# Moving the segment-difference step of the SSD decay matrix from the Pool engine to the Scalar engine

A Trainium2 kernel in raw Bass, reviewed for correctness before it was run.

## The reference

~~~python
import numpy as np
import jax
import jax.numpy as jnp
def _softmax(x, axis=-1):
    return jax.nn.softmax(x, axis=axis)
def _gelu(x):
    return jax.nn.gelu(x, approximate=True)
def _silu(x):
    return jax.nn.silu(x)
def _sigmoid(x):
    return jax.nn.sigmoid(x)
def _layernorm(x, axis=-1, eps=1e-05):
    m = jnp.mean(x, axis=axis, keepdims=True)
    v = jnp.var(x, axis=axis, keepdims=True)
    return (x - m) / jnp.sqrt(v + eps)
def _scatter_add(tgt, idx, src, axis=0):
    return tgt.at[idx].add(src)
def _segment_sum(src, seg, n):
    return jax.ops.segment_sum(src, seg, n)
kernel_name = 'mk_seq_preln_d1_jaxref_r4_4fa99f'
def setup_inputs(seed: int=0):
    np.random.seed(seed)
    _w = jnp.asarray
    def _L0_attn_setup():
        import jax, jax.numpy as jnp
        import numpy as np
        N_HIDDEN = 512
        N_HEADS = 64
        EXPAND = 2
        D_STATE = 128
        D_CONV = 4
        CHUNK = 128
        DT_MIN = 0.001
        DT_MAX = 0.1
        INNER = EXPAND * N_HIDDEN
        HEAD_DIM = INNER // N_HEADS
        CONV_DIM = INNER + 2 * D_STATE
        D_IN_PROJ = 2 * INNER + 2 * D_STATE + N_HEADS
        EPS = 1e-06
        def _segsum(x):
            t = x.shape[-1]
            cs = jnp.cumsum(x, axis=-1)
            seg = cs[..., :, None] - cs[..., None, :]
            mask = jnp.tril(jnp.ones((t, t), dtype=bool))
            return jnp.where(mask, seg, -jnp.inf)
        def _ssd(x, dt, a, b_mat, c_mat, d, dt_bias):
            bsz, seq, h, p = x.shape
            dt = jnp.clip(jax.nn.softplus(dt + dt_bias), DT_MIN, DT_MAX)
            d_res = d.reshape(1, 1, h, 1) * x
            x_disc = x * dt[..., None]
            a_disc = a * dt
            ch = lambda t_: t_.reshape(bsz, seq // CHUNK, CHUNK, *t_.shape[2:])
            x_blk, b_blk, c_blk = (ch(x_disc), ch(b_mat), ch(c_mat))
            a_blk = jnp.transpose(ch(a_disc), (0, 3, 1, 2))
            a_cum = jnp.cumsum(a_blk, axis=-1)
            l_mat = jnp.exp(_segsum(a_blk))
            y_diag = jnp.einsum('bclhn,bcshn,bhcls,bcshp->bclhp', c_blk, b_blk, l_mat, x_blk)
            decay_states = jnp.exp(a_cum[..., -1:] - a_cum)
            states = jnp.einsum('bclhn,bhcl,bclhp->bchpn', b_blk, decay_states, x_blk)
            states = jnp.concatenate([jnp.zeros_like(states[:, :1]), states], axis=1)
            a_end = jnp.pad(a_cum[..., -1], ((0, 0), (0, 0), (1, 0)))
            decay_chunk = jnp.exp(_segsum(a_end))
            new_states = jnp.einsum('bhzc,bchpn->bzhpn', decay_chunk, states)
            states = new_states[:, :-1]
            y_off = jnp.einsum('bclhn,bchpn,bhcl->bclhp', c_blk, states, jnp.exp(a_cum))
            y = (y_diag + y_off).reshape(bsz, seq, h, p)
            return y + d_res
        key = jax.random.key(seed)
        ks = jax.random.split(key, 10)
        B, L = (2, 512)
        s = lambda fan_in: 1.0 / np.sqrt(fan_in)
        return {'x': jax.random.normal(ks[0], (B, L, N_HIDDEN), jnp.float32), 'W_in': jax.random.normal(ks[1], (N_HIDDEN, D_IN_PROJ), jnp.float32) * s(N_HIDDEN), 'b_in': jnp.zeros((D_IN_PROJ,), jnp.float32), 'conv_w': jax.random.normal(ks[2], (D_CONV, 1, CONV_DIM), jnp.float32) * s(D_CONV), 'conv_b': jnp.zeros((CONV_DIM,), jnp.float32), 'A_log': jnp.log(jnp.arange(1, N_HEADS + 1, dtype=jnp.float32)), 'dt_bias': jax.random.normal(ks[3], (N_HEADS,), jnp.float32) * 0.1, 'D_param': jnp.ones((N_HEADS,), jnp.float32), 'norm_w': jnp.ones((INNER,), jnp.float32), 'W_out': jax.random.normal(ks[4], (INNER, N_HIDDEN), jnp.float32) * s(INNER), 'b_out': jnp.zeros((N_HIDDEN,), jnp.float32)}
    _L0_attn_in = _L0_attn_setup()
    def _L0_ffn_setup():
        import jax, jax.numpy as jnp
        import numpy as np
        E = 32
        K = 4
        G = 4
        TG = 2
        H = 512
        F = 256
        FS = 512
        SCALE = 2.0
        B, S = (2, 256)
        N = B * S
        CAP = 2 * (N * K // E)
        def _gate(x, gate_w, gate_bias):
            logits = x @ gate_w.T
            scores = jax.nn.sigmoid(logits)
            sc = scores + gate_bias
            n = x.shape[0]
            grp = sc.reshape(n, G, E // G)
            group_scores = jax.lax.top_k(grp, 2)[0].sum(-1)
            _, gidx = jax.lax.top_k(group_scores, TG)
            gmask = jnp.zeros((n, G), sc.dtype).at[jnp.arange(n)[:, None], gidx].set(1.0)
            smask = jnp.repeat(gmask, E // G, axis=1)
            tmp = jnp.where(smask > 0, sc, 0.0)
            _, topk_idx = jax.lax.top_k(tmp, K)
            topk_w = jnp.take_along_axis(scores, topk_idx, axis=1)
            topk_w = topk_w / (topk_w.sum(-1, keepdims=True) + 1e-20)
            return (topk_idx, topk_w * SCALE)
        def _moe(x, topk_idx, topk_w, w1, w2, w3):
            n = x.shape[0]
            flat_e = topk_idx.reshape(-1)
            oh = jax.nn.one_hot(flat_e, E, dtype=jnp.int32)
            pos = (jnp.cumsum(oh, axis=0) * oh).sum(-1) - 1
            keep = pos < CAP
            slot = jnp.where(keep, pos, CAP)
            x_rep = jnp.repeat(x, K, axis=0)
            buf = jnp.zeros((E, CAP, H), x.dtype).at[flat_e, slot].set(x_rep, mode='drop')
            h = jax.nn.silu(jnp.einsum('ech,ehf->ecf', buf, w1)) * jnp.einsum('ech,ehf->ecf', buf, w3)
            ob = jnp.einsum('ecf,efh->ech', h, w2)
            y = ob[flat_e, jnp.minimum(slot, CAP - 1)]
            y = jnp.where(keep[:, None], y, 0.0)
            return (y.reshape(n, K, H) * topk_w[:, :, None]).sum(1)
        key = jax.random.key(seed)
        ks = jax.random.split(key, 9)
        w = 0.02
        return {'hidden_states': jax.random.normal(ks[0], (B, S, H), jnp.float32), 'gate_w': jax.random.normal(ks[1], (E, H), jnp.float32) * w, 'gate_bias': jax.random.normal(ks[2], (E,), jnp.float32) * w, 'w1': jax.random.normal(ks[3], (E, H, F), jnp.float32) * w, 'w2': jax.random.normal(ks[4], (E, F, H), jnp.float32) * w, 'w3': jax.random.normal(ks[5], (E, H, F), jnp.float32) * w, 'shared_gate': jax.random.normal(ks[6], (H, FS), jnp.float32) * w, 'shared_up': jax.random.normal(ks[7], (H, FS), jnp.float32) * w, 'shared_down': jax.random.normal(ks[8], (FS, H), jnp.float32) * w}
    _L0_ffn_in = _L0_ffn_setup()
    _d = {'L0_attn_x': _L0_attn_in['x'], 'L0_attn_W_in': _L0_attn_in['W_in'], 'L0_attn_b_in': _L0_attn_in['b_in'], 'L0_attn_conv_w': _L0_attn_in['conv_w'], 'L0_attn_conv_b': _L0_attn_in['conv_b'], 'L0_attn_A_log': _L0_attn_in['A_log'], 'L0_attn_dt_bias': _L0_attn_in['dt_bias'], 'L0_attn_D_param': _L0_attn_in['D_param'], 'L0_attn_norm_w': _L0_attn_in['norm_w'], 'L0_attn_W_out': _L0_attn_in['W_out'], 'L0_attn_b_out': _L0_attn_in['b_out'], 'L0_ffn_gate_w': _L0_ffn_in['gate_w'], 'L0_ffn_gate_bias': _L0_ffn_in['gate_bias'], 'L0_ffn_w1': _L0_ffn_in['w1'], 'L0_ffn_w2': _L0_ffn_in['w2'], 'L0_ffn_w3': _L0_ffn_in['w3'], 'L0_ffn_shared_gate': _L0_ffn_in['shared_gate'], 'L0_ffn_shared_up': _L0_ffn_in['shared_up'], 'L0_ffn_shared_down': _L0_ffn_in['shared_down']}
    _x0 = _d['L0_attn_x']
    _d['L0_attn_x'] = jax.random.normal(jax.random.fold_in(jax.random.key(seed), 1), (4, 512, 512), dtype=_x0.dtype)
    del _x0
    return _d
def reference(L0_attn_x, L0_attn_W_in, L0_attn_b_in, L0_attn_conv_w, L0_attn_conv_b, L0_attn_A_log, L0_attn_dt_bias, L0_attn_D_param, L0_attn_norm_w, L0_attn_W_out, L0_attn_b_out, L0_ffn_gate_w, L0_ffn_gate_bias, L0_ffn_w1, L0_ffn_w2, L0_ffn_w3, L0_ffn_shared_gate, L0_ffn_shared_up, L0_ffn_shared_down):
    def _L0_attn_ref(x, W_in, b_in, conv_w, conv_b, A_log, dt_bias, D_param, norm_w, W_out, b_out):
        import jax, jax.numpy as jnp
        import numpy as np
        N_HIDDEN = 512
        N_HEADS = 64
        EXPAND = 2
        D_STATE = 128
        D_CONV = 4
        CHUNK = 128
        DT_MIN = 0.001
        DT_MAX = 0.1
        INNER = EXPAND * N_HIDDEN
        HEAD_DIM = INNER // N_HEADS
        CONV_DIM = INNER + 2 * D_STATE
        D_IN_PROJ = 2 * INNER + 2 * D_STATE + N_HEADS
        EPS = 1e-06
        def _segsum(x):
            t = x.shape[-1]
            cs = jnp.cumsum(x, axis=-1)
            seg = cs[..., :, None] - cs[..., None, :]
            mask = jnp.tril(jnp.ones((t, t), dtype=bool))
            return jnp.where(mask, seg, -jnp.inf)
        def _ssd(x, dt, a, b_mat, c_mat, d, dt_bias):
            bsz, seq, h, p = x.shape
            dt = jnp.clip(jax.nn.softplus(dt + dt_bias), DT_MIN, DT_MAX)
            d_res = d.reshape(1, 1, h, 1) * x
            x_disc = x * dt[..., None]
            a_disc = a * dt
            ch = lambda t_: t_.reshape(bsz, seq // CHUNK, CHUNK, *t_.shape[2:])
            x_blk, b_blk, c_blk = (ch(x_disc), ch(b_mat), ch(c_mat))
            a_blk = jnp.transpose(ch(a_disc), (0, 3, 1, 2))
            a_cum = jnp.cumsum(a_blk, axis=-1)
            l_mat = jnp.exp(_segsum(a_blk))
            y_diag = jnp.einsum('bclhn,bcshn,bhcls,bcshp->bclhp', c_blk, b_blk, l_mat, x_blk)
            decay_states = jnp.exp(a_cum[..., -1:] - a_cum)
            states = jnp.einsum('bclhn,bhcl,bclhp->bchpn', b_blk, decay_states, x_blk)
            states = jnp.concatenate([jnp.zeros_like(states[:, :1]), states], axis=1)
            a_end = jnp.pad(a_cum[..., -1], ((0, 0), (0, 0), (1, 0)))
            decay_chunk = jnp.exp(_segsum(a_end))
            new_states = jnp.einsum('bhzc,bchpn->bzhpn', decay_chunk, states)
            states = new_states[:, :-1]
            y_off = jnp.einsum('bclhn,bchpn,bhcl->bclhp', c_blk, states, jnp.exp(a_cum))
            y = (y_diag + y_off).reshape(bsz, seq, h, p)
            return y + d_res
        B, L, _ = x.shape
        zxbcdt = x @ W_in + b_in
        z = zxbcdt[..., :INNER]
        xBC = zxbcdt[..., INNER:INNER + CONV_DIM]
        dt = zxbcdt[..., -N_HEADS:]
        xp = jnp.pad(xBC, ((0, 0), (D_CONV - 1, 0), (0, 0)))
        xBC = jax.lax.conv_general_dilated(xp, conv_w, window_strides=(1,), padding='VALID', dimension_numbers=('NWC', 'WIO', 'NWC'), feature_group_count=CONV_DIM) + conv_b
        xBC = jax.nn.silu(xBC)
        x_ssm = xBC[..., :INNER].reshape(B, L, N_HEADS, HEAD_DIM)
        b_mat = jnp.broadcast_to(xBC[..., INNER:INNER + D_STATE][:, :, None, :], (B, L, N_HEADS, D_STATE))
        c_mat = jnp.broadcast_to(xBC[..., INNER + D_STATE:][:, :, None, :], (B, L, N_HEADS, D_STATE))
        a = -jnp.exp(A_log)
        y = _ssd(x_ssm, dt, a, b_mat, c_mat, D_param, dt_bias)
        y = y.reshape(B, L, INNER)
        y = y * jax.nn.silu(z)
        y = y * jax.lax.rsqrt(jnp.mean(y * y, axis=-1, keepdims=True) + EPS) * norm_w
        return y @ W_out + b_out
    def _L0_ffn_ref(hidden_states, gate_w, gate_bias, w1, w2, w3, shared_gate, shared_up, shared_down):
        import jax, jax.numpy as jnp
        import numpy as np
        E = 32
        K = 4
        G = 4
        TG = 2
        H = 512
        F = 256
        FS = 512
        SCALE = 2.0
        B, S = (2, 256)
        N = B * S
        CAP = 2 * (N * K // E)
        def _gate(x, gate_w, gate_bias):
            logits = x @ gate_w.T
            scores = jax.nn.sigmoid(logits)
            sc = scores + gate_bias
            n = x.shape[0]
            grp = sc.reshape(n, G, E // G)
            group_scores = jax.lax.top_k(grp, 2)[0].sum(-1)
            _, gidx = jax.lax.top_k(group_scores, TG)
            gmask = jnp.zeros((n, G), sc.dtype).at[jnp.arange(n)[:, None], gidx].set(1.0)
            smask = jnp.repeat(gmask, E // G, axis=1)
            tmp = jnp.where(smask > 0, sc, 0.0)
            _, topk_idx = jax.lax.top_k(tmp, K)
            topk_w = jnp.take_along_axis(scores, topk_idx, axis=1)
            topk_w = topk_w / (topk_w.sum(-1, keepdims=True) + 1e-20)
            return (topk_idx, topk_w * SCALE)
        def _moe(x, topk_idx, topk_w, w1, w2, w3):
            n = x.shape[0]
            flat_e = topk_idx.reshape(-1)
            oh = jax.nn.one_hot(flat_e, E, dtype=jnp.int32)
            pos = (jnp.cumsum(oh, axis=0) * oh).sum(-1) - 1
            keep = pos < CAP
            slot = jnp.where(keep, pos, CAP)
            x_rep = jnp.repeat(x, K, axis=0)
            buf = jnp.zeros((E, CAP, H), x.dtype).at[flat_e, slot].set(x_rep, mode='drop')
            h = jax.nn.silu(jnp.einsum('ech,ehf->ecf', buf, w1)) * jnp.einsum('ech,ehf->ecf', buf, w3)
            ob = jnp.einsum('ecf,efh->ech', h, w2)
            y = ob[flat_e, jnp.minimum(slot, CAP - 1)]
            y = jnp.where(keep[:, None], y, 0.0)
            return (y.reshape(n, K, H) * topk_w[:, :, None]).sum(1)
        b, s, h = hidden_states.shape
        x = hidden_states.reshape(-1, h)
        topk_idx, topk_w = _gate(x, gate_w, gate_bias)
        out = _moe(x, topk_idx, topk_w, w1, w2, w3)
        shared = jax.nn.silu(x @ shared_gate) * (x @ shared_up) @ shared_down
        return (out + shared).reshape(b, s, h)
    x = L0_attn_x
    x = x + _L0_attn_ref(_layernorm(x, axis=-1), L0_attn_W_in, L0_attn_b_in, L0_attn_conv_w, L0_attn_conv_b, L0_attn_A_log, L0_attn_dt_bias, L0_attn_D_param, L0_attn_norm_w, L0_attn_W_out, L0_attn_b_out)
    x = x + _L0_ffn_ref(_layernorm(x, axis=-1), L0_ffn_gate_w, L0_ffn_gate_bias, L0_ffn_w1, L0_ffn_w2, L0_ffn_w3, L0_ffn_shared_gate, L0_ffn_shared_up, L0_ffn_shared_down)
    return x
_drawn_inputs = setup_inputs
def setup_inputs(seed=0):
    import zlib
    import numpy as np
    out = dict(_drawn_inputs(seed))
    spreads = {'L0_attn_b_in': (0.0, 0.1),
     'L0_attn_conv_b': (0.0, 0.1),
     'L0_attn_D_param': (1.0, 0.2),
     'L0_attn_norm_w': (1.0, 0.2),
     'L0_attn_b_out': (0.0, 0.1)}
    factors = {'L0_attn_dt_bias': 8.0,
     'L0_ffn_gate_w': 3.523,
     'L0_ffn_gate_bias': 6.1,
     'L0_ffn_w1': 3.415,
     'L0_ffn_w2': 3.338,
     'L0_ffn_w3': 3.35}
    for name, (base, spread) in spreads.items():
        noise = np.random.default_rng([zlib.crc32(name.encode()), seed]).standard_normal(out[name].shape)
        drawn = base * np.exp(spread * noise) if base else spread * noise
        out[name] = jnp.asarray(drawn.astype(out[name].dtype))
    for name, factor in factors.items():
        out[name] = (out[name] * factor).astype(out[name].dtype)
    return out
~~~

## The kernel before

This version passed the check below.

Parts that the change does not touch are left out, as marked.

~~~python
from contextlib import ExitStack
import concourse.bass as bass
from concourse import mybir
ALU = mybir.AluOpType
ACT = mybir.ActivationFunctionType
AX = mybir.AxisListType
F32 = mybir.dt.float32
BF16 = mybir.dt.bfloat16
I32 = mybir.dt.int32
U32 = mybir.dt.uint32
P = 128
HID = 512
KH = HID // P
INNER = 1024
HEADS = 64
HD = INNER // HEADS
KI = INNER // P
CT = (INNER + 2 * P) // P
TAPS = 4
HALO = TAPS - 1
Z0, X0, B0, DT0 = 0, INNER, 2 * INNER, 2 * INNER + 2 * P
PROJ = DT0 + HEADS
TOKENS = 2048
CHUNKS = TOKENS // P
PER_SEQ = 4
LN_EPS, RMS_EPS = 1e-5, 1e-6
DT_MIN, DT_MAX = 1e-3, 1e-1
PIECES = 4
PH = HEADS // PIECES
EXPERTS = 32
GROUPS = 4
GE = EXPERTS // GROUPS
TOPK = 4
CAP = 128
F = 256
KF = F // P
FS = 512
KS = FS // P
ROUTED_SCALE = 2.0
IDC = 6
# ... lines 41 to 56 left out
def run_steps(eng, step, loads_ahead=False):
    last = CHUNKS - 1
    def at(n):
        return Chunk(n, n % 2, n // 2) if 0 <= n <= last else None
    def peeled(n):
        step(at(n), at(n - 1), at(n + 2) if loads_ahead else at(n + 1))
# ... lines 63 to 71 left out
def mamba_stage(nc, x, W_in, b_in, conv_w, conv_b, A_log, dt_bias, D_param, norm_w, W_out, b_out,
                cum_dram, x2_dram):
    with ExitStack() as ctx:
        def sb(name, shape, dt=F32):
            return ctx.enter_context(nc.sbuf_tensor(name, shape, dt))
        def sem(name):
            return ctx.enter_context(nc.semaphore(name))
        bank = [ctx.enter_context(nc.psum_tensor(f"bank{i}", [P, 512], F32)) for i in range(8)]
# ... lines 80 to 83 left out
        ones = sb("ones", [P, P])
        keep = sb("keep", [P, CHUNKS])
        half_exp = sb("half_exp", [P, 1])
        rows = sb("rows", [68, P])
        cols = sb("cols", [P, 68])
        hw = sb("hw", [P, TAPS * CT])
        hb = sb("hb", [P, CT])
        zb = sb("zb", [P, INNER])
        bo = sb("bo", [P, HID])
        bdt = sb("bdt", [P, HEADS])
        bdt2 = sb("bdt2", [P, HEADS])
        neg_a = sb("neg_a", [P, HEADS])
        dpar = sb("dpar", [P, HEADS])
        x_in = sb("x_in", [P, 2, HID])
        xb = sb("xb", [P, 2, HID])
        stat = sb("stat", [P, 6])
        mv = sb("mv", [P, 2])
        carrier = sb("carrier", [P, 1])
        carrier2 = sb("carrier2", [P, PIECES])
        eps = sb("eps", [P, 2])
        vpe = sb("vpe", [P, 1])
        rstd = sb("rstd", [P, 1])
        xn = sb("xn", [P, HID])
        xnT = sb("xnT", [P, KH, P])
        dtm = sb("dtm", [P, HEADS])
        edt = sb("edt", [P, HEADS])
        den = sb("den", [P, HEADS])
        sw = sb("sw", [P, HEADS])
        sw2 = sb("sw2", [P, HEADS])
        poly = sb("poly", [P, HEADS])
        dts = sb("dts", [P, 2, HEADS])
        adt = sb("adt", [P, HEADS])
        cum = sb("cum", [P, 3, HEADS])
        ecum = sb("ecum", [P, 3, HEADS])
        ekeep = sb("ekeep", [P, 2, 2, HEADS])
        ncum = sb("ncum", [P, 2, HEADS])
        wdec = sb("wdec", [P, 2, HEADS])
        cumT = sb("cumT", [HEADS, P])
        cin = sb("cin", [P, CT, HALO + P])
        cv = sb("cv", [P, CT, P])
        th = sb("th", [P, CT, P])
        ct = sb("ct", [P, 2, P])
        sz = sb("sz", [P, 2, INNER])
        tz = sb("tz", [P, INNER])
        cbm = sb("cbm", [P, 2, P])
        bs = sb("bs", [P, 2, P])
        xs = sb("xs", [P, 2, INNER])
        xd = sb("xd", [P, 2, INNER])
        xdec = sb("xdec", [P, 2, INNER])
        cumb = sb("cumb", [P, 2, PH, P])
        L = sb("L", [P, PIECES, PH, P])
        S = sb("S", [P, INNER])
        y = sb("y", [P, INNER])
        yT = sb("yT", [P, KI, P])
# ... lines 138 to 142 left out
        x_ld = [sem("x_ld0"), sem("x_ld1")]
        cum_st = sem("cum_st")
        cumb_ld = [sem("cumb_ld0"), sem("cumb_ld1")]
        x2_st = [sem("x2_st0"), sem("x2_st1")]
        pool_set = sem("pool_set"); consts = sem("consts"); cols_ps = sem("cols_ps")
        vset = sem("vset"); aset = sem("aset"); params = sem("params"); s_zero = sem("s_zero")
        xnT_ps = sem("xnT_ps"); dt_ps = sem("dt_ps"); bc_ps = sem("bc_ps"); z_ps = sem("z_ps")
        cum_ps = sem("cum_ps"); diag_ps = sem("diag_ps"); off_ps = sem("off_ps")
        state_ps = sem("state_ps"); cb_ps = sem("cb_ps"); x_ps = sem("x_ps"); yT_ps = sem("yT_ps")
        out_ps = sem("out_ps"); xT_ps = sem("xT_ps")
        v_own = sem("v_own"); v_own2 = sem("v_own2")
        var_rd = sem("var_rd"); xn_rd = sem("xn_rd"); dtm_rd = sem("dtm_rd"); adt_rd = sem("adt_rd")
        bc_ev = sem("bc_ev"); bcc_rd = sem("bcc_rd"); z_ev = sem("z_ev"); cumT_rd = sem("cumT_rd")
        dif_rd = sem("dif_rd"); bct_rd = sem("bct_rd"); wdec_rd = sem("wdec_rd"); m_rd = sem("m_rd")
        off_ev = sem("off_ev"); y_rd = sem("y_rd"); S_rd = sem("S_rd"); cb_rd = sem("cb_rd")
        xc_rd = sem("xc_rd"); xt_rd = sem("xt_rd"); x2_rd = sem("x2_rd")
        xnT_rd = sem("xnT_rd"); edt_rd = sem("edt_rd"); tbc_rd = sem("tbc_rd"); tz_rd = sem("tz_rd")
        ecum_rd = sem("ecum_rd"); l_rd = sem("l_rd"); ssq_rd = sem("ssq_rd"); yT_rd = sem("yT_rd")
        tx_rd = sem("tx_rd"); xs_rd = sem("xs_rd")
        g_var = sem("g_var"); g_ssq = sem("g_ssq"); g_xdec = sem("g_xdec"); rstd_rd = sem("rstd_rd"); rstd2_rd = sem("rstd2_rd")
        xb_rd = sem("xb_rd"); seg_rd = sem("seg_rd"); s_dec = sem("s_dec"); xd_rd = sem("xd_rd")
        block = ctx.enter_context(nc.Block())
        x_rows = x.rearrange("b (c p) h -> (b c) p h", p=P)
        x2_rows = x2_dram.rearrange("(c p) h -> c p h", p=P)
        @block.sync
        def _(sp):
            def load_x(c):
                sp.dma_start(x_in[:, c.p, :], x_rows[c.n, :, :]).then_inc(x_ld[c.p], 16)
            load_x(Chunk(0, 0, 0))
            load_x(Chunk(1, 1, 0))
            for k in range(KH):
                sp.dma_start(win[:, k, :], W_in[k * P:(k + 1) * P, :]).then_inc(win_in, 16)
            sp.dma_start(wout[:, :, :], W_out.rearrange("(k p) h -> p k h", p=P)).then_inc(wout_in, 16)
            def step(cur, prev, nxt):
                if cur:
                    n = cur.n
                    wait(sp, cumT_rd, n + 1)
                    sp.dma_start(cum_dram[cur.p], cumT[:, :]).then_inc(cum_st, 16)
                    wait(sp, cum_st, 16 * n + 16)
                    back = cum_dram[cur.p].rearrange("(q h) l -> q (h l)", q=PIECES)
                    def piece(q):
                        wait(sp, l_rd, 4 * n + q - 1)
                        sp.dma_start(cumb[:, q % 2].rearrange("p h l -> p (h l)"),
                                     back[q:q + 1, :].to_broadcast([P, PH * P])).then_inc(cumb_ld[q % 2], 16)
                    piece(0)
                    piece(1)
                    if nxt:
                        wait(sp, xb_rd, n + 1)
                        wait(sp, xn_rd, n + 1)
                        sp.dma_start(x_in[:, cur.p, :], x_rows[n + 2, :, :]).then_inc(x_ld[cur.p], 16)
# ... lines 193 to 202 left out
        def _(pool):
            nc.gpsimd.memset(ident[:, :], 0.0).then_inc(pool_set, 1)
            nc.gpsimd.memset(tri[:, :], 1.0).then_inc(pool_set, 1)
            nc.gpsimd.memset(ones[:, :], 1.0).then_inc(consts, 1)
            nc.gpsimd.memset(half_exp[:, :], -0.5).then_inc(pool_set, 1)
            nc.gpsimd.memset(eps[:, 0:1], LN_EPS).then_inc(pool_set, 1)
            nc.gpsimd.memset(eps[:, 1:2], RMS_EPS).then_inc(pool_set, 1)
            nc.gpsimd.memset(keep[:, :], 1.0).then_inc(pool_set, 1)
            pool.wait_ge(pool_set, 6)
            nc.gpsimd.affine_select(out=ident[:, :], in_=ident[:, :], compare_op=ALU.not_equal, fill=1.0,
                                    base=0, pattern=[[-1, P]], channel_multiplier=1).then_inc(consts, 1)
            nc.gpsimd.affine_select(out=tri[:, :], in_=tri[:, :], compare_op=ALU.is_ge, fill=0.0,
                                    base=0, pattern=[[1, P]], channel_multiplier=-1).then_inc(consts, 1)
            nc.gpsimd.memset(keep[:, :].rearrange("p (s c) -> p s c", c=PER_SEQ)[:, :, 0:1], 0.0)\
                .then_inc(consts, 1)
            nc.gpsimd.memset(S[:, :], 0.0).then_inc(S_rd, 1)
            nc.gpsimd.memset(cin[:, :, :], 0.0).then_inc(s_zero, 1)
            def root(src, e, tmp, dst, own, done):
                own.then(nc.gpsimd.tensor_tensor(tmp[:, :], src, eps[:, e:e + 1], ALU.add))
                nc.gpsimd.tensor_tensor(dst[:, :], tmp[:, :], half_exp[:, :], ALU.pow).then_inc(done, 1)
            def differences(c, q):
                wait(pool, cumb_ld[q % 2], 32 * c.n + 16 * (q // 2) + 16)
                wait(pool, cumT_rd, c.n + 1)
                nc.gpsimd.tensor_tensor(carrier2[:, q:q + 1], half_exp[:, :], half_exp[:, :], ALU.add)
                for h in range(PH):
                    row = cumb[:, q % 2, h, :]
                    ins = nc.gpsimd.tensor_scalar(row, row, ncum[:, c.p, q * PH + h:q * PH + h + 1], 0.0,
                                                  ALU.add, ALU.min)
                ins.then_inc(seg_rd, 1)
            def norm_root(c):
                wait(pool, var_rd, c.n + 1)
                root(mv[:, 1:2], 0, vpe, rstd, Own(pool, g_var, 1, c.n), rstd_rd)
            norm_root(Chunk(0, 0, 0))
            def step(cur, prev, nxt):
                if prev:
                    differences(prev, 2)
                    differences(prev, 3)
                if cur:
                    wait(pool, x_ld[cur.p], 16 * cur.h + 16)
                    wait(pool, x2_rd, cur.n - 1)
                    wait(pool, vec_in, 16 * 12)
                    nc.gpsimd.tensor_tensor(xb[:, cur.p, :], x_in[:, cur.p, :], bo[:, :], ALU.add)\
                        .then_inc(xb_rd, 1)
                if prev:
                    wait(pool, off_ps, prev.n + 1)
                    wait(pool, wdec_rd, prev.n + 1)
                    nc.gpsimd.tensor_tensor(S[:, :].rearrange("p (h d) -> p h d", d=HD),
                                            S[:, :].rearrange("p (h d) -> p h d", d=HD),
                                            over_heads(ekeep[:, prev.p, 1, :], HD), ALU.mult).then_inc(s_dec, 1)
                if nxt:
                    norm_root(nxt)
                if prev:
                    wait(pool, x2_rd, prev.n)
                    wait(pool, ssq_rd, prev.n + 1)
                    root(ssq[:, :], 1, vpe2, rstd2, Own(pool, g_ssq, 1, prev.n), rstd2_rd)
                if cur:
                    wait(pool, xs_rd, cur.n + 1)
                    wait(pool, wdec_rd, cur.n + 1)
                    wait(pool, S_rd, cur.n)
                    xv = xs[:, cur.p, :].rearrange("p (h d) -> p h d", d=HD)
                    nc.gpsimd.tensor_tensor(xd[:, cur.p, :].rearrange("p (h d) -> p h d", d=HD), xv,
                                            over_heads(dts[:, cur.p, :], HD), ALU.mult)
                    Own(pool, g_xdec, 1, cur.n).then(nc.gpsimd.tensor_tensor(
                        xdec[:, cur.p, :].rearrange("p (h d) -> p h d", d=HD), xv,
                        over_heads(wdec[:, cur.p, :], HD), ALU.mult))
                    nc.gpsimd.tensor_tensor(xv, xv, over_heads(dpar[:, :], HD), ALU.mult).then_inc(xd_rd, 1)
                    differences(cur, 0)
                    differences(cur, 1)
            run_steps(pool, step)
        @block.scalar
        def _(act):
            def vec(dst, src):
                act.dma_start(dst, src).then_inc(vec_in, 16)
            def spread(dst, src):
                vec(dst, src.rearrange("(a n) -> a n", a=1).to_broadcast([P, src.shape[0]]))
            vec(rows[0:40, :], conv_w.rearrange("j a (t p) -> (j a t) p", p=P))
            vec(rows[40:50, :], b_in[X0:DT0].rearrange("(t p) -> t p", p=P))
            vec(rows[50:60, :], conv_b.rearrange("(t p) -> t p", p=P))
            vec(rows[60:68, :], norm_w.rearrange("(t p) -> t p", p=P))
            spread(bdt[:, :], b_in[DT0:PROJ])
            spread(bdt2[:, :], dt_bias)
            spread(neg_a[:, :], A_log)
            spread(dpar[:, :], D_param)
            spread(zb[:, 0:512], b_in[0:512])
            spread(zb[:, 512:1024], b_in[512:1024])
            spread(bo[:, 0:256], b_out[0:256])
            spread(bo[:, 256:512], b_out[256:512])
            act.wait_ge(vec_in, 16 * 12)
            nc.scalar.activation(neg_a[:, :], neg_a[:, :], ACT.Exp).then_inc(aset, 1)
            def decays(c, q):
                wait(act, seg_rd, 4 * c.n + q + 1)
                wait(act, diag_ps, 4 * c.n + (0 if q >= 2 else q - 3))
                nc.scalar.activation(L[:, q, :, :], cumb[:, q % 2, :, :], ACT.Exp).then_inc(l_rd, 1)
            def step(cur, prev, nxt):
                if cur:
                    wait(act, xnT_ps, cur.n + 1)
                    nc.scalar.activation(xnT[:, :, :].rearrange("p k t -> p (k t)"), bank[0][:, :], ACT.Copy)\
                        .then_inc(xnT_rd, 1)
                    wait(act, dtm_rd, cur.n + 1)
                    nc.scalar.activation(edt[:, :], dtm[:, :], ACT.Exp).then_inc(edt_rd, 1)
                if prev:
                    decays(prev, 2)
                if cur:
                    wait(act, bcc_rd, cur.n + 1)
                    nc.scalar.activation(th[:, KI:CT, :], cv[:, KI:CT, :], ACT.Tanh).then_inc(tbc_rd, 1)
                if prev:
                    decays(prev, 3)
                if cur:
                    wait(act, z_ev, cur.n + 1)
                    nc.scalar.activation(tz[:, :], sz[:, cur.p, :], ACT.Tanh).then_inc(tz_rd, 1)
                    wait(act, dif_rd, cur.n + 1)
                    nc.scalar.activation(ecum[:, :, :], cum[:, :, :], ACT.Exp).then_inc(ecum_rd, 1)
                if prev:
                    wait(act, yT_ps, prev.n + 1)
                    wait(act, rstd2_rd, prev.n)
                    nc.scalar.activation(yT[:, :, :].rearrange("p k t -> p (k t)"), y[:, :], ACT.Square,
                                         scale=INNER ** -0.5, accum_out=ssq[:, :]).then_inc(ssq_rd, 1)
                    act.wait_ge(ssq_rd, prev.n + 1)
                    for j in range(2):
# ... lines 322 to 324 left out
                if cur:
                    for j in range(2):
                        wait(act, xc_rd, 2 * cur.n + j + 1)
                        nc.scalar.activation(th[:, 4 * j:4 * j + 4, :], cv[:, 4 * j:4 * j + 4, :], ACT.Tanh)\
                            .then_inc(tx_rd, 1)
                    wait(act, xT_ps, cur.n + 1)
                    wait(act, y_rd, cur.n - 1)
                    for j in range(2):
                        ins = nc.scalar.activation(xs[:, cur.p, 512 * j:512 * j + 512], bank[2 + j][:, :], ACT.Copy)
                    ins.then_inc(xs_rd, 1)
                    decays(cur, 0)
                    decays(cur, 1)
            run_steps(act, step)
        @block.vector
        def _(dve):
            dve.wait_ge(cols_ps, 1)
            nc.vector.tensor_copy(cols[:, :], bank[0][:, 0:68]).then_inc(vset, 1)
            dve.wait_ge(vset, 1)
            nc.vector.tensor_scalar(hw[:, :], cols[:, 0:40], 0.5, None, ALU.mult).then_inc(vset, 1)
            nc.vector.tensor_scalar(hb[:, :], cols[:, 50:60], 0.5, None, ALU.mult).then_inc(vset, 1)
            dve.wait_ge(vec_in, 16 * 12)
            nc.vector.tensor_tensor(bdt[:, :], bdt[:, :], bdt2[:, :], ALU.add).then_inc(vset, 1)
            nc.vector.tensor_scalar(zb[:, :], zb[:, :], 0.5, None, ALU.mult).then_inc(vset, 1)
            dve.wait_ge(aset, 1)
            nc.vector.tensor_scalar(neg_a[:, :], neg_a[:, :], -1.0, None, ALU.mult).then_inc(vset, 1)
            dve.wait_ge(vset, 6)
            dve.wait_ge(s_zero, 1)
# ... lines 352 to 364 left out
            def masked(c, q):
                wait(dve, l_rd, 4 * c.n + q + 1)
                piece = L[:, q, :, :]
                nc.vector.tensor_tensor(piece, piece, cbm[:, c.p:c.p + 1, :].to_broadcast([P, PH, P]),
                                        ALU.mult).then_inc(m_rd, 1)
            def steplen(c, own):
                wait(dve, dt_ps, c.n + 1)
                own.then(nc.vector.tensor_tensor(dtm[:, :], bank[1][:, 0:HEADS], bdt[:, :], ALU.add))
                nc.vector.tensor_scalar(dtm[:, :], dtm[:, :], 0.0, None, ALU.min).then_inc(dtm_rd, 1)
                wait(dve, edt_rd, c.n + 1)
                own.then(nc.vector.tensor_scalar(den[:, :], edt[:, :], 0.2, 2.0, ALU.min, ALU.add))
                own.then(nc.vector.reciprocal(den[:, :], den[:, :]))
                own.then(nc.vector.scalar_tensor_tensor(out=sw[:, :], in0=edt[:, :], scalar=0.2, in1=den[:, :],
                                                        op0=ALU.min, op1=ALU.mult))
                own.then(nc.vector.tensor_tensor(sw2[:, :], sw[:, :], sw[:, :], ALU.mult))
                own.then(nc.vector.tensor_scalar(poly[:, :], sw2[:, :], 2 / 7, 2 / 5, ALU.mult, ALU.add))
# ... lines 381 to 383 left out
                own.then(nc.vector.scalar_tensor_tensor(out=poly[:, :], in0=poly[:, :], scalar=2.0, in1=sw[:, :],
                                                        op0=ALU.add, op1=ALU.mult))
                own.then(nc.vector.tensor_scalar(dts[:, c.p, :], poly[:, :], DT_MAX, DT_MIN, ALU.min, ALU.max))
                nc.vector.tensor_tensor(adt[:, :], dts[:, c.p, :], neg_a[:, :], ALU.mult).then_inc(adt_rd, 1)
            def convolve(t0, tiles, own, done):
# ... lines 389 to 400 left out
            def take(c, t0, tiles, src, own, evacuated):
                own.then(nc.vector.tensor_scalar(cin[:, t0:t0 + tiles, 0:HALO], cin[:, t0:t0 + tiles, P:P + HALO],
                                                 keep[:, bass.ds(c.n, 1)], None, ALU.mult))
                bias = over_heads(cols[:, 40 + t0:40 + t0 + tiles], P)
                nc.vector.tensor_tensor(cin[:, t0:t0 + tiles, HALO:HALO + P],
                                        src.rearrange("p (t l) -> p t l", l=P), bias, ALU.add).then_inc(evacuated, 1)
            def step(cur, prev, nxt):
                own = Own(dve, v_own, FRONT, cur.n) if cur else None
                own2 = Own(dve, v_own2, BACK, prev.n) if prev else None
                if prev:
                    masked(prev, 0)
# ... lines 412 to 415 left out
                if cur:
# ... lines 417 to 419 left out
                    convolve(KI, 2, own, bcc_rd)
                    wait(dve, z_ps, cur.n + 1)
                    for j in range(2):
                        ins = nc.vector.scalar_tensor_tensor(out=sz[:, cur.p, 512 * j:512 * j + 512],
                                                             in0=bank[3 + j][:, :], scalar=0.5,
                                                             in1=zb[:, 512 * j:512 * j + 512],
                                                             op0=ALU.mult, op1=ALU.add)
                    ins.then_inc(z_ev, 1)
                    wait(dve, tbc_rd, cur.n + 1)
                    nc.vector.scalar_tensor_tensor(out=cv[:, KI, :], in0=th[:, KI, :], scalar=1.0, in1=cv[:, KI, :],
                                                   op0=ALU.add, op1=ALU.mult)
                    nc.vector.scalar_tensor_tensor(out=ct[:, cur.p, :], in0=th[:, KI + 1, :], scalar=1.0,
                                                   in1=cv[:, KI + 1, :], op0=ALU.add, op1=ALU.mult).then_inc(bct_rd, 1)
                    wait(dve, cum_ps, cur.n + 1)
                    own.then(nc.vector.tensor_copy(cum[:, 0:2, :],
                                                   bank[5][:, 0:2 * HEADS].rearrange("p (a h) -> p a h", a=2)))
                    wait(dve, cum_st, 16 * cur.n)
                    wait(dve, l_rd, 4 * cur.n - 4)
                    nc.vector.tensor_scalar(ncum[:, cur.p, :], cum[:, 0, :], -1.0, None, ALU.mult)
                    nc.vector.tensor_copy(cumT[:, :], bank[5][0:HEADS, 2 * HEADS:2 * HEADS + P]).then_inc(cumT_rd, 1)
                    nc.vector.tensor_tensor(cum[:, 2, :], cum[:, 1, :], cum[:, 0, :], ALU.subtract)\
                        .then_inc(dif_rd, 1)
                if prev:
                    masked(prev, 2)
                    masked(prev, 3)
                if cur:
                    wait(dve, tz_rd, cur.n + 1)
                    own.then(nc.vector.scalar_tensor_tensor(out=sz[:, cur.p, :], in0=tz[:, :], scalar=1.0,
                                                            in1=sz[:, cur.p, :], op0=ALU.add, op1=ALU.mult))
                    wait(dve, ecum_rd, cur.n + 1)
                    nc.vector.tensor_scalar(ekeep[:, cur.p, :, :], ecum[:, 0:2, :], keep[:, bass.ds(cur.n, 1)], None,
                                            ALU.mult)
                    nc.vector.tensor_tensor(wdec[:, cur.p, :], ecum[:, 2, :], dts[:, cur.p, :], ALU.mult)\
                        .then_inc(wdec_rd, 1)
                    wait(dve, wdec_rd, cur.n + 1)
                if prev:
                    m = prev.n
# ... lines 457 to 470 left out
                    own2.then(ins)
                    wait(dve, xd_rd, m + 1)
                    own2.then(nc.vector.tensor_tensor(y[:, :], y[:, :], xs[:, prev.p, :], ALU.add))
                    nc.vector.tensor_tensor(y[:, :], y[:, :], sz[:, prev.p, :], ALU.mult).then_inc(y_rd, 1)
                    wait(dve, state_ps, m + 1)
                    wait(dve, s_dec, m + 1)
                    for j in range(2):
                        ins = nc.vector.tensor_tensor(S[:, 512 * j:512 * j + 512], S[:, 512 * j:512 * j + 512],
# ... lines 479 to 493 left out
                if cur:
                    for j in range(2):
                        wait(dve, tx_rd, 2 * cur.n + j + 1)
                        ins = nc.vector.scalar_tensor_tensor(out=cv[:, 4 * j:4 * j + 4, :],
                                                             in0=th[:, 4 * j:4 * j + 4, :], scalar=1.0,
# ... lines 499 to 512 left out
            FRONT = 10 + 1 + 3 + 1 + 1 + 2 * (1 + 3)
            BACK = 2
            norm(Chunk(0, 0, 0))
            dve.wait_ge(wout_in, 16)
            for k in range(KI):
                ins = nc.vector.tensor_scalar(wout[:, k, :], wout[:, k, :], cols[:, 60 + k:61 + k], None, ALU.mult)
            ins.then_inc(params, 1)
            run_steps(dve, step)
        @block.tensor
        def _(pe):
# ... lines 523 to 526 left out
            def step(cur, prev, nxt):
                if cur:
# ... lines 529 to 538 left out
                    for k in range(KH):
                        ins = nc.tensor.matmul(bank[1][:, 0:HEADS], xnT[:, k, :], win[:, k, DT0:PROJ],
                                               start=(k == 0), stop=(k == KH - 1))
                    ins.then_inc(dt_ps, 1)
                    wait(pe, xs_rd, n)
                    for t in range(2):
                        for k in range(KH):
# ... lines 546 to 554 left out
                    wait(pe, adt_rd, n + 1)
                    nc.tensor.matmul(bank[5][:, 0:HEADS], tri[:, :], adt[:, :], start=True, stop=True)
                    nc.tensor.matmul(bank[5][:, HEADS:2 * HEADS], ones[:, :], adt[:, :], start=True, stop=True)
                    nc.tensor.matmul(bank[5][0:HEADS, 2 * HEADS:2 * HEADS + P], adt[:, :], tri[:, :],
                                     start=True, stop=True).then_inc(cum_ps, 1)
                if prev:
                    m = prev.n
                    wait(pe, xd_rd, m + 1)
                    wait(pe, yT_rd, m)
                    for q in range(PIECES):
                        wait(pe, m_rd, 4 * m + q + 1)
                        for h in range(q * PH, (q + 1) * PH):
                            at = HD * (h % 32)
                            ins = nc.tensor.matmul(bank[6 + h // 32][:, at:at + HD], L[:, q, h % PH, :],
                                                   xd[:, prev.p, h * HD:(h + 1) * HD], start=True, stop=True)
                        ins.then_inc(diag_ps, 1)
# ... lines 571 to 583 left out
                    else:
                        wait(pe, xs_rd, m + 1)
                    for j in range(2):
                        ins = nc.tensor.matmul(bank[2 + j][:, :], bs[:, prev.p, :],
# ... lines 588 to 629 left out
def moe_stage(nc, x2_dram, xn2_dram, gate_w, gate_bias, w1, w2, w3, shared_gate, shared_up, shared_down, out):
    with ExitStack() as ctx:
        def sb(name, shape, dt=F32):
            return ctx.enter_context(nc.sbuf_tensor(name, shape, dt))
        def sem(name):
            return ctx.enter_context(nc.semaphore(name))
        bank = [ctx.enter_context(nc.psum_tensor(f"mbank{i}", [P, 512], F32)) for i in range(8)]
        SLOT_BANK = 6
        NBUF = 4
# ... lines 639 to 641 left out
        ones = sb("m_ones", [P, P], BF16)
        half_exp = sb("m_half_exp", [P, 1])
        eps = sb("m_eps", [P, 1])
        carrier = sb("m_carrier", [P, 1])
# ... lines 646 to 694 left out
        R = sb("R", [P, 2, EXPERTS, IDC], BF16)
# ... lines 696 to 787 left out
        def _(pool):
            nc.gpsimd.memset(ident[:, :], 0.0).then_inc(g_set, 1)
            nc.gpsimd.memset(tri_f[:, :], 1.0).then_inc(g_set, 1)
            nc.gpsimd.memset(low[:, :, :], 1.0).then_inc(g_set, 1)
            nc.gpsimd.memset(half_exp[:, :], -0.5).then_inc(g_set, 1)
            nc.gpsimd.memset(eps[:, :], LN_EPS).then_inc(g_set, 1)
            nc.gpsimd.memset(zeros[:, :], 0.0).then_inc(g_set2, 1)
# ... lines 795 to 806 left out
            def norm_root(c):
                wait(pool, var_rd, c.n + 1)
                Own(pool, g_var, 1, c.n).then(nc.gpsimd.tensor_tensor(vpe[:, :], mv[:, 1:2], eps[:, :], ALU.add))
                nc.gpsimd.tensor_tensor(rstd[:, :], vpe[:, :], half_exp[:, :], ALU.pow).then_inc(rstd_rd, 1)
            norm_root(Chunk(0, 0, 0))
            def step(cur, prev, nxt):
# ... lines 813 to 819 left out
            def gather(e, j, i):
# ... lines 821 to 823 left out
                wait(pool, g_car, e - 1)
                nc.gpsimd.tensor_tensor(gcar[:, p:p + 1], half_exp[:, :], half_exp[:, :], ALU.add).then_inc(g_car, 1)
                nc.gpsimd.indirect_dma_start(
                    out=xe[p][:, :], out_offset=None, in_=xn2_dram,
                    in_offset=bass.IndirectOffsetOnAxis(ap=src_ix[p][:, 0:1], axis=0),
                    bounds_check=TOKENS - 1, oob_is_err=True).then_inc(xe_ld[p], 16)
            def scatter(e, j, i):
# ... lines 831 to 834 left out
                wait(pool, g_car2, e - 1)
                nc.gpsimd.tensor_tensor(gcar[:, 2 + p:3 + p], half_exp[:, :], half_exp[:, :], ALU.add)\
                    .then_inc(g_car2, 1)
                nc.gpsimd.indirect_dma_start(
                    out=out, out_offset=bass.IndirectOffsetOnAxis(ap=dst_ix[p][:, 0:1], axis=0),
                    in_=ob[p][:, :], in_offset=None, bounds_check=TOKENS + P - 1, oob_is_err=True,
                    compute_op=ALU.add).then_inc(add_st, 16)
            def expert(e, j, i):
# ... lines 843 to 852 left out
        def _(act):
            def step(cur, prev, nxt):
# ... lines 855 to 862 left out
                if prev:
                    wait(act, gu_ps, prev.n + 1)
                    nc.scalar.activation(tg[:, :], bank[1][:, :], ACT.Tanh, scale=0.5).then_inc(tg_rd, 1)
                if cur:
                    wait(act, lg_ps, cur.n + 1)
                    wait(act, sel_rd, cur.n)
                    nc.scalar.activation(tl[:, :], bank[4][:, 0:EXPERTS], ACT.Tanh, scale=0.5).then_inc(tl_rd, 1)
            run_steps(act, step)
            def turn_expert(e, j, i):
# ... lines 872 to 875 left out
            def weigh_expert(e, j, i):
# ... lines 877 to 879 left out
                wait(act, add_st, 16 * (e - 1))
                nc.scalar.activation(ob[p][:, :], bank[4 + p][:, :], ACT.Copy, scale=wcol[:, p:p + 1]).then_inc(ob_rd, 1)
            def expert(e, j, i):
                wait(act, gue_ps, e + 1)
                wait(act, he_rd, e)
                nc.scalar.activation(te[:, :], bank[2 + j % 2][:, 0:F], ACT.Tanh, scale=0.5).then_inc(te_rd, 1)
                if not (isinstance(e, int) and e + 1 >= EXPERTS):
                    turn_expert(e + 1, (j + 1) % 4, i)
# ... lines 888 to 893 left out
        def _(dve):
# ... lines 895 to 903 left out
            dve.wait_ge(v_set, 8)
            nc.vector.tensor_scalar(dump[:, :], row_f[:, :], float(TOKENS), None, ALU.add).then_inc(v_set, 1)
            for p in range(2):
                nc.vector.memset(R[:, p, :, 2:3], 1.0).then_inc(v_set, 1)
                nc.vector.tensor_scalar(R[:, p, :, 1:2].rearrange("p e c -> p (e c)"), one32[:, :], row_f[:, 0:1],
                                        None, ALU.mult).then_inc(v_set, 1)
            dve.wait_ge(gw_ps, 1)
            nc.vector.tensor_copy(gwT[:, :, :], bank[0][:, 0:KH * EXPERTS].rearrange("p (k e) -> p k e", e=EXPERTS))\
                .then_inc(v_set, 1)
            dve.wait_ge(v_set, 14)
            COUNT = 3
# ... lines 915 to 926 left out
            def choose(c, own):
# ... lines 928 to 941 left out
                own.then(nc.vector.tensor_reduce(rank[:, :], above[:, :, :], AX.X, ALU.add))
                own.then(nc.vector.tensor_scalar(rank[:, :], rank[:, :], 2.0, None, ALU.is_lt))
                own.then(nc.vector.tensor_tensor(masked[:, :].rearrange("p (g e) -> p g e", e=GE),
                                                 sc[:, :].rearrange("p (g e) -> p g e", e=GE),
# ... lines 946 to 948 left out
                fourth = best8[:, TOPK - 1:TOPK]
                nc.vector.tensor_scalar(gt[:, :], masked[:, :], fourth, None, ALU.is_gt)
                own.then(nc.vector.tensor_scalar(eq[:, :], masked[:, :], fourth, None, ALU.is_equal))
                nc.vector.tensor_reduce(need[:, :], gt[:, :], AX.X, ALU.add)
                own.then(nc.vector.tensor_tensor_scan(eqc[:, :], one32[:, :], eq[:, :], 0.0, ALU.mult, ALU.add))
# ... lines 954 to 960 left out
                own.then(nc.vector.tensor_reduce(wsum[:, :], wt[:, :], AX.X, ALU.add))
                own.then(nc.vector.tensor_scalar(wsum[:, :], wsum[:, :], 1e-20, None, ALU.add))
                own.then(nc.vector.reciprocal(wsum[:, :], wsum[:, :]))
                own.then(nc.vector.tensor_scalar(wt[:, :], wt[:, :], wsum[:, 0:1], ROUTED_SCALE, ALU.mult, ALU.mult))
# ... lines 965 to 970 left out
                nc.vector.tensor_copy(col[5], wt[:, :])
                nc.vector.tensor_scalar(col[0], one32[:, :], tile_f[:, bass.ds(c.n, 1)], None, ALU.mult)\
                    .then_inc(sel_rd, 1)
                wait(dve, sel_rd, c.n + 1)
# ... lines 975 to 1007 left out
            CHOICE = 25
# ... lines 1009 to 1026 left out
            def source(e, j, i):
                p = j % 2
                wait(dve, xe_ld[p], 16 * turns(e, j, i))
                nc.vector.tensor_scalar(src_ix[p][:, :], tok[:, bass.ds(e, 1)], 1.0, None, ALU.mult).then_inc(ix_rd, 1)
            def target(e, j, i):
                p = j % 2
# ... lines 1033 to 1144 left out
def build(nc, x, W_in, b_in, conv_w, conv_b, A_log, dt_bias, D_param, norm_w, W_out, b_out,
          gate_w, gate_bias, w1, w2, w3, shared_gate, shared_up, shared_down, out):
    cum_dram = nc.dram_tensor("cum_rows", (2, HEADS, P), F32, kind="Internal").ap()
    x2_dram = nc.dram_tensor("x2_rows", (TOKENS, HID), F32, kind="Internal").ap()
    xn2_dram = nc.dram_tensor("xn2_rows", (TOKENS, HID), F32, kind="Internal").ap()
# ... lines 1150 to 1152 left out
_INS = ["L0_attn_x", "L0_attn_W_in", "L0_attn_b_in", "L0_attn_conv_w", "L0_attn_conv_b", "L0_attn_A_log",
# ... lines 1154 to 1156 left out
def kernel(**inputs):
# ... lines 1158 to 1162 left out
    for name in _INS:
        a = np.ascontiguousarray(inputs[name])
        arrays[f"in_{name}"] = a
        args.append(nc.dram_tensor(f"in_{name}", a.shape, mybir.dt.from_np(a.dtype), kind="ExternalInput").ap())
    out = nc.dram_tensor("out_0", (TOKENS + P, HID), F32, kind="ExternalOutput").ap()
# ... lines 1168 to 1172 left out
~~~

## The change

The decay matrix needs exp(min(cum_l - cum_s, 0)) per head. The Pool engine used to form the clamped difference in place in `cumb`, and the Scalar engine then took the exponential. This version forms max(cum_s - cum_l, 0) on the Scalar engine, as a Relu with scale -1 and a per-partition bias, and negates it inside the exponential with `scale=-1.0`. Pool is relieved of 68 instructions per chunk, and the cross-engine hand-off through `seg_rd` becomes a Scalar-engine wait on its own work.

~~~diff
--- before.py
+++ after.py
@@ -98,9 +98,8 @@
         xb = sb("xb", [P, 2, HID])
         stat = sb("stat", [P, 6])
         mv = sb("mv", [P, 2])
         carrier = sb("carrier", [P, 1])
-        carrier2 = sb("carrier2", [P, PIECES])
         eps = sb("eps", [P, 2])
         vpe = sb("vpe", [P, 1])
         rstd = sb("rstd", [P, 1])
         xn = sb("xn", [P, HID])
@@ -115,9 +114,9 @@
         adt = sb("adt", [P, HEADS])
         cum = sb("cum", [P, 3, HEADS])
         ecum = sb("ecum", [P, 3, HEADS])
         ekeep = sb("ekeep", [P, 2, 2, HEADS])
-        ncum = sb("ncum", [P, 2, HEADS])
+        cum_s = sb("cum_s", [P, 2, HEADS])
         wdec = sb("wdec", [P, 2, HEADS])
         cumT = sb("cumT", [HEADS, P])
         cin = sb("cin", [P, CT, HALO + P])
         cv = sb("cv", [P, CT, P])
@@ -157,11 +156,11 @@
         off_ev = sem("off_ev"); y_rd = sem("y_rd"); S_rd = sem("S_rd"); cb_rd = sem("cb_rd")
         xc_rd = sem("xc_rd"); xt_rd = sem("xt_rd"); x2_rd = sem("x2_rd")
         xnT_rd = sem("xnT_rd"); edt_rd = sem("edt_rd"); tbc_rd = sem("tbc_rd"); tz_rd = sem("tz_rd")
         ecum_rd = sem("ecum_rd"); l_rd = sem("l_rd"); ssq_rd = sem("ssq_rd"); yT_rd = sem("yT_rd")
-        tx_rd = sem("tx_rd"); xs_rd = sem("xs_rd")
+        tx_rd = sem("tx_rd"); seg_rd = sem("seg_rd"); xs_rd = sem("xs_rd")
         g_var = sem("g_var"); g_ssq = sem("g_ssq"); g_xdec = sem("g_xdec"); rstd_rd = sem("rstd_rd"); rstd2_rd = sem("rstd2_rd")
-        xb_rd = sem("xb_rd"); seg_rd = sem("seg_rd"); s_dec = sem("s_dec"); xd_rd = sem("xd_rd")
+        xb_rd = sem("xb_rd"); s_dec = sem("s_dec"); xd_rd = sem("xd_rd")
         block = ctx.enter_context(nc.Block())
         x_rows = x.rearrange("b (c p) h -> (b c) p h", p=P)
         x2_rows = x2_dram.rearrange("(c p) h -> c p h", p=P)
         @block.sync
@@ -219,25 +218,13 @@
             nc.gpsimd.memset(cin[:, :, :], 0.0).then_inc(s_zero, 1)
             def root(src, e, tmp, dst, own, done):
                 own.then(nc.gpsimd.tensor_tensor(tmp[:, :], src, eps[:, e:e + 1], ALU.add))
                 nc.gpsimd.tensor_tensor(dst[:, :], tmp[:, :], half_exp[:, :], ALU.pow).then_inc(done, 1)
-            def differences(c, q):
-                wait(pool, cumb_ld[q % 2], 32 * c.n + 16 * (q // 2) + 16)
-                wait(pool, cumT_rd, c.n + 1)
-                nc.gpsimd.tensor_tensor(carrier2[:, q:q + 1], half_exp[:, :], half_exp[:, :], ALU.add)
-                for h in range(PH):
-                    row = cumb[:, q % 2, h, :]
-                    ins = nc.gpsimd.tensor_scalar(row, row, ncum[:, c.p, q * PH + h:q * PH + h + 1], 0.0,
-                                                  ALU.add, ALU.min)
-                ins.then_inc(seg_rd, 1)
             def norm_root(c):
                 wait(pool, var_rd, c.n + 1)
                 root(mv[:, 1:2], 0, vpe, rstd, Own(pool, g_var, 1, c.n), rstd_rd)
             norm_root(Chunk(0, 0, 0))
             def step(cur, prev, nxt):
-                if prev:
-                    differences(prev, 2)
-                    differences(prev, 3)
                 if cur:
                     wait(pool, x_ld[cur.p], 16 * cur.h + 16)
                     wait(pool, x2_rd, cur.n - 1)
                     wait(pool, vec_in, 16 * 12)
@@ -265,10 +252,8 @@
                     Own(pool, g_xdec, 1, cur.n).then(nc.gpsimd.tensor_tensor(
                         xdec[:, cur.p, :].rearrange("p (h d) -> p h d", d=HD), xv,
                         over_heads(wdec[:, cur.p, :], HD), ALU.mult))
                     nc.gpsimd.tensor_tensor(xv, xv, over_heads(dpar[:, :], HD), ALU.mult).then_inc(xd_rd, 1)
-                    differences(cur, 0)
-                    differences(cur, 1)
             run_steps(pool, step)
         @block.scalar
         def _(act):
             def vec(dst, src):
@@ -289,11 +274,18 @@
             spread(bo[:, 256:512], b_out[256:512])
             act.wait_ge(vec_in, 16 * 12)
             nc.scalar.activation(neg_a[:, :], neg_a[:, :], ACT.Exp).then_inc(aset, 1)
             def decays(c, q):
+                wait(act, cumb_ld[q % 2], 32 * c.n + 16 * (q // 2) + 16)
+                wait(act, cumT_rd, c.n + 1)
+                for h in range(PH):
+                    row = cumb[:, q % 2, h, :]
+                    ins = nc.scalar.activation(row, row, ACT.Relu, scale=-1.0,
+                                               bias=cum_s[:, c.p, q * PH + h:q * PH + h + 1])
+                ins.then_inc(seg_rd, 1)
                 wait(act, seg_rd, 4 * c.n + q + 1)
                 wait(act, diag_ps, 4 * c.n + (0 if q >= 2 else q - 3))
-                nc.scalar.activation(L[:, q, :, :], cumb[:, q % 2, :, :], ACT.Exp).then_inc(l_rd, 1)
+                nc.scalar.activation(L[:, q, :, :], cumb[:, q % 2, :, :], ACT.Exp, scale=-1.0).then_inc(l_rd, 1)
             def step(cur, prev, nxt):
                 if cur:
                     wait(act, xnT_ps, cur.n + 1)
                     nc.scalar.activation(xnT[:, :, :].rearrange("p k t -> p (k t)"), bank[0][:, :], ACT.Copy)\
@@ -434,9 +426,9 @@
                     own.then(nc.vector.tensor_copy(cum[:, 0:2, :],
                                                    bank[5][:, 0:2 * HEADS].rearrange("p (a h) -> p a h", a=2)))
                     wait(dve, cum_st, 16 * cur.n)
                     wait(dve, l_rd, 4 * cur.n - 4)
-                    nc.vector.tensor_scalar(ncum[:, cur.p, :], cum[:, 0, :], -1.0, None, ALU.mult)
+                    nc.vector.tensor_copy(cum_s[:, cur.p, :], cum[:, 0, :])
                     nc.vector.tensor_copy(cumT[:, :], bank[5][0:HEADS, 2 * HEADS:2 * HEADS + P]).then_inc(cumT_rd, 1)
                     nc.vector.tensor_tensor(cum[:, 2, :], cum[:, 1, :], cum[:, 0, :], ALU.subtract)\
                         .then_inc(dif_rd, 1)
                 if prev:
~~~

## The check

The check is the build for the chip, then a run in the instruction-level simulator with its race detector on. The run must end, and the outputs must be finite and agree with the reference within bounds. The ways it can end:

A. it passes
B. a data race: two accesses to the same memory (SBUF, PSUM or DRAM) that nothing orders, a PSUM bank conflict among them
C. a semaphore race: a wait that different increments can meet, or an increment or clear that is not ordered with a wait and can change what the wait sees
D. deadlock or hang: instructions wait on each other for ever, whether the build finds the cycle, the simulator stops, or the run times out
E. NaN or inf turns up in an output or on the way
F. wrong values: finite, but they differ from the reference by more than the check allows
G. a read of memory that was never written or still holds another tile's data, or an access out of bounds
H. the build refuses the kernel: no space, an operand or instruction that the hardware rules do not allow, or a check of the builder such as low-precision accumulation
I. the chip stops the program with an error

## The review, before the run

**Numerics.** The old path computed `min(row + ncum, 0)` with `ncum = -cum`, then Exp. The new path computes Relu(-row + cum_s), then Exp with scale -1. Partition is s and the free axis is l, so both give exp(min(cum_l - cum_s, 0)). For l < s, Relu gives 0 and Exp gives 1, and `cbm` masks that region as before. Differences reach at most about 64 · 0.1 · 128 = 819, and they enter Exp negated, so the result underflows to 0 and cannot overflow. The affine step is one rounded fp32 operation, equivalent to the old add.

**cumb, load to Relu.** The loads on `cumb_ld[q % 2]` are two per chunk per buffer. Load (n, q) therefore brings the count to 16·(2n + q//2 + 1), which is exactly `32 * c.n + 16 * (q // 2) + 16`. Load q+2 is issued only after `wait(sp, l_rd, 4 * n + q - 1)`, shifted by two. The Scalar engine signals that after it has waited on the earlier load, so no later increment can satisfy an earlier wait.

**cumb, Relu to Exp.** This is a same-engine read after write. It is closed by `ins.then_inc(seg_rd, 1)` and `wait(act, seg_rd, 4 * c.n + q + 1)`. Pieces run on this engine in the order (n,0), (n,1), (n,2), (n,3), with the last two in the following step, so the count is 4n+q+1. Signalling only the last of 16 rows relies on in-order completion. The two `xs` copies before `xs_rd` on this engine already rely on the same thing.

**cumb, reuse.** The next DMA waits for `l_rd`, raised by the Exp that follows all 16 Relus. The Relu reads and writes and the Exp read are all covered.

**cum_s.** DVE writes it just before the `cumT` copy that raises `cumT_rd`, and the Scalar engine waits `cumT_rd` ≥ n+1. Its source `cum[:, 0, :]` is settled by `own.then`. The new copy, like the old multiply, is outside the `own` count, so `FRONT` stays right. Parity reuse: chunk n overwrites what chunk n-2 read. `wait(dve, l_rd, 4 * cur.n - 4)` means all four pieces of n-2 are finished.

**cum_dram.** The write for chunk n must follow the broadcast reads of n-2. The chain is `cumT_rd`, then DVE's `l_rd` wait, then the Scalar engine's `cumb_ld` waits. It is one link shorter and still complete.

**Orders that went through Pool.**
- `xs` is rewritten after `y_rd` ≥ n-1. DVE raises that after `xd_rd`, so Pool has finished with chunk n-2.
- `xd` and `xdec` rewrites wait `S_rd` ≥ n. The memset supplies the first increment, so this means the state update of n-2, and PE's diagonal and state matmuls before it, are done.
- DVE gets `xb` through `xd_rd`, which follows it in Pool order.
- `ekeep` is protected by `s_dec`.
- `dts` and `wdec` are protected by `xd_rd`.
- `rstd2` and `ssq` keep their explicit waits.

None of these needs the old `seg_rd` edge from Pool.

**Deadlock.** The Scalar engine now waits directly for what it formerly awaited through Pool. `cumT_rd` is already implied by its earlier `dif_rd` wait, since the increment precedes `dif_rd` in DVE order. Pool only loses waits. No new cycle appears, and the peeled first and last steps keep the same pairing.

**Build.** The bias slice is `[P, 1]` fp32. The Trainium skill's "ScalarE: Activation LUTs" page allows a per-partition bias together with an immediate scale. It also lists Relu among the fillers in every table set, so no extra table switch is needed. SBUF use falls slightly and the semaphore count is unchanged. L's write-after-read wait on `diag_ps` is untouched.

**Least trusted place.** The old Pool code put a `carrier2` instruction between its waits and the first pointer-scalar operation. The new code puts register-valued waits directly before a pointer-bias activation. `weigh_expert` already places `wait(act, add_st, 16 * (e - 1))` directly before an activation with `scale=wcol[:, p:p + 1]`, so this form is accepted on this engine. Some PE and DVE lines are not shown, which leaves a small chance of a lost transitive order.

Chances: A 87%, B 4%, C 1%, D 2%, E 1%, F 2%, G 1%, H 2%, I 0%.

Forecast: A.

## The result

The version passed the check.

## Which parts matter

Each of these was run through the same check:

- the change without its part at lines 102 to 102 (from `carrier2 = sb("carrier2", [P, PIECES])`) of the kernel before: passed the check

## Why

The version passed, so the build, the race detector and the value comparison all accepted it. The reasons below are read from the code. The only partial run shown concerns `carrier2`.

**cumb between Relu and Exp.** Both instructions are now on the Scalar engine, and the Exp reads all 16 rows the Relus have just written. The code does not rely on program order alone. The last row carries `ins.then_inc(seg_rd, 1)`, and `wait(act, seg_rd, 4 * c.n + q + 1)` stands before the Exp. The engine takes pieces in the order (n,0), (n,1), (n,2), (n,3), so piece q of chunk n brings `seg_rd` to exactly 4n+q+1. Without that wait, a read after write on one engine would rest on program order alone. The same kernel also makes this engine wait on its own work with `act.wait_ge(ssq_rd, prev.n + 1)` after the Square. A version without the wait was not run.

**cumb against its DMA.** Each buffer takes two loads per chunk. Load (n, q) leaves `cumb_ld[q % 2]` at 32n + 16(q//2) + 16, the value waited for. The next load into the buffer waits at `wait(sp, l_rd, 4 * n + q - 1)`. With g = 4n+q, the buffer's previous piece is g-2, and its Exp brings `l_rd` to g-1. That Exp follows its Relus, so the buffer is free.

**cum_s.** The bias comes from a two-slot copy, not from `cum`. Pieces 2 and 3 of chunk n run in the step in which chunk n+1 is current, and DVE rewrites `cum[:, 0:2, :]` in that step. A bias taken from `cum` would have needed a further wait (not run). The slot of chunk n is rewritten by chunk n+2, behind `wait(dve, l_rd, 4 * cur.n - 4)`, which is 4n+4 there: all four pieces of chunk n are done. The first read is ordered by `wait(act, cumT_rd, c.n + 1)`, since the copy into `cum_s` precedes the `cumT` copy on DVE.

**Signs.** The old code formed min(cum_l - cum_s, 0). The new code forms max(cum_s - cum_l, 0), and the Exp negates it with `scale=-1.0`. Multiplying by -1 is exact, so one rounding remains, as before. With the step length capped at 0.1 and |a| up to 64, the difference can reach about 813 (127 steps of at most 6.4). Negated, it underflows to 0. If `scale=-1.0` were missing from the Exp, large differences would overflow to inf (not run).

**Orders that ran through Pool.** Formerly the Scalar engine's wait on `seg_rd` for piece 0 also told it that Pool had finished `xd`, `xdec` and the in-place `xs` product of that chunk. That edge is gone. The rewrite of `xs` still has `wait(act, y_rd, cur.n - 1)`. DVE raises `y_rd` after `wait(dve, xd_rd, m + 1)`, so Pool's use of the slot is over. `ssq` has its own `wait(act, rstd2_rd, prev.n)`.

**No cycle.** The Scalar engine waits directly for the two things Pool used to wait for, and Pool only loses waits.

**carrier2.** Keeping its declaration also passed. Its removal is housekeeping: after the change nothing shown writes or reads it.

The evidence does not settle which of the new waits are strictly needed, since no run left one out. The orders that pass through lines not printed rest on the pass alone.

## On a chip

Nothing shown ran on a chip. The Trainium skill's "ScalarE: Activation LUTs" page says hardware Exp is a spline, measured up to 165 ULP off on [1,2); whether chip values stay within the bounds is not shown. It also gives a per-instruction cost for pointer-bias activations, and the pass does not show what 64 more of them per chunk cost in time.

## The review in hindsight

The forecast was right. The deciding step was to treat Relu followed by Exp as a read after write on one engine and close it with `wait(act, seg_rd, 4 * c.n + q + 1)`. The review then checked the edges that disappear when work leaves Pool, among them the `xs` rewrite through `y_rd` and `xd_rd`.

Its doubt about a register-valued wait directly before a pointer-bias activation was closed by a precedent in the kernel, `weigh_expert`, and the pass agrees.

One step was thinner than it should be. For the buffer's next load it says the `l_rd` wait is "shifted by two" without working out the value. With g = 4n+q, the previous user is piece g-2 and its count is g-1, which is the value in the line. The conclusion was correct.

## What to carry to other kernels

When a producer moves onto its consumer's engine, keep a semaphore wait between the two if the consumer reads what the producer has just written; the Trainium skill's "VectorE: DVE Perf Modes" page reports stale reads on one engine without one. List every order the old cross-engine wait gave in passing and find the line that still gives it. If a sign is flipped to fit another function, follow it through to the exponential and check the largest magnitude.
